# A change to a kernel

A Trainium2 kernel in raw Bass. Each change is traced through the code before it is run; then its result is given, and at the end why.

## The inputs

The reference program's inputs, by name, type and shape:

~~~text
x: float32 [2, 2048, 512]
ctx_1024: float32 [2, 128, 512]
mask_Bx1x1xS2_ik0: int32 [2, 1, 1, 128]
mask_1x1xSxS2_ik0: int32 [1, 1, 2048, 128]
g_xattn: float32 [1]
g_ffn: float32 [1]
L0_xattn_Wq: float32 [512, 512]
L0_xattn_bq: float32 [512]
L0_xattn_Wk: float32 [512, 512]
L0_xattn_bk: float32 [512]
L0_xattn_Wv: float32 [512, 512]
L0_xattn_bv: float32 [512]
L0_ffn_router: float32 [512, 8]
L0_ffn_experts_gate: float32 [8, 512, 256]
L0_ffn_experts_up: float32 [8, 512, 256]
L0_ffn_experts_down: float32 [8, 256, 512]
L0_ffn_shared_gate: float32 [512, 512]
L0_ffn_shared_up: float32 [512, 512]
L0_ffn_shared_down: float32 [512, 512]
~~~

## The kernel

This version passes the check below. Parts that the changes do not touch are left out, as marked.

~~~python
from contextlib import ExitStack
import concourse.bass as bass
import numpy as np
from concourse import mybir
F32, F16 = mybir.dt.float32, mybir.dt.float16
I32, U32 = mybir.dt.int32, mybir.dt.uint32
ALU = mybir.AluOpType
ACT = mybir.ActivationFunctionType
AX = mybir.AxisListType
P = 128
B, S, E = 2, 2048, 512
T = 128
H, D = 16, 32
NX, DX, DS, TOP = 8, 256, 512, 2
TOK = B * S
NT = TOK // P
EC = E // P
# ... lines 18 to 32 left out
def build(nc, x, ctx_t, pad, sub, gates, wq_t, wk_t, wv_t, bq, bk, bv, router, w_gu, w_down, s_gu, s_down, out):
# ... lines 34 to 42 left out
    with ExitStack() as ctx:
        def sb(name, shape, dt=F32):
            return ctx.enter_context(nc.sbuf_tensor(name, shape, dt))
        def sems(names):
            return [ctx.enter_context(nc.semaphore(n)) for n in names.split()]
        bank = [ctx.enter_context(nc.psum_tensor(f"bank{i}", [P, 512], F32)) for i in range(8)]
# ... lines 49 to 52 left out
        EXPERT_CHUNKS, DOWN_CHUNKS = NX * EC * 2 * DX // CH, NX * XD // CH
# ... lines 54 to 57 left out
        def slot(i):
            return weights[:, i * CH:(i + 1) * CH]
# ... lines 60 to 63 left out
        def shared_halves(i):
            return [gu[:, SHARED_AT + (2 * i + k) * CH:SHARED_AT + (2 * i + k + 1) * CH] for k in range(2)]
# ... lines 66 to 69 left out
        before = sb("before", [P, P], F16)
# ... lines 71 to 76 left out
        bq_s = sb("bq_s", [P, EC])
# ... lines 78 to 86 left out
        w_scale = sb("w_scale", [P, 6])
        w_back = sb("w_back", [P, 6])
# ... lines 89 to 112 left out
        k_t = carve(B * EC * T).rearrange("p (c b t) -> p c b t", b=B, c=EC)
        vaug = carve(B * H * (D + 1)).rearrange("p (b h d) -> p b h d", b=B, h=H)
        score = [carve(H * T) for _ in range(2)]
        wk_s = score[0].rearrange("p (c n) -> p c n", c=EC)
        wv_s = score[1].rearrange("p (c n) -> p c n", c=EC)
        probs_t = [carve(HG * T) for _ in range(2)]
# ... lines 119 to 125 left out
        q_t = [carve(E) for _ in range(2)]
        attn = carve(E)
        X1_AT = top[0]
        x1 = [carve(E) for _ in range(2)]
        xn2 = [carve(E) for _ in range(2)]
        MIXED_END = top[0]
        bv_s = attn
        ctx_s = arena[:, MIXED_END - 2 * E:MIXED_END].rearrange("p (c n) -> p c n", c=EC)
        x2t = [carve(E).bitcast(F16) for _ in range(2)]
        s_x1, s_t, s_base = carve(E), carve(DS), carve(E)
        s_h_hi, s_h_lo = carve(DS // 2).bitcast(F16), carve(DS // 2).bitcast(F16)
        MASKS_AT = top[0]
        sub_raw = carve(T).bitcast(I32)
        sub_bias = carve(T)
        mask_bias = [carve(T) for _ in range(2)]
        peaks_of = [carve(H) for _ in range(2)]
# ... lines 142 to 146 left out
        inv_sum = carve(H)
# ... lines 148 to 170 left out
        def by_expert(w):
            return w.rearrange("p (x n) -> p x n", n=XD)
        def down_raw(i):
            if i in (0, 3):
                return slot(EXPERT_CHUNKS)
            at = {1: DOWN_CHUNKS, 2: DOWN_CHUNKS - 1}[i] * CH
            return arena[:, at:at + CH]
        def down_halves(i):
            by_half = down[:, 2 * i * CH:2 * (i + 1) * CH].rearrange("p (x a n) -> p x a n", a=2, n=XD)
            return by_half[:, :, 0], by_half[:, :, 1]
# ... lines 181 to 216 left out
        small_in, kv_in, v_in, wq_in = sems("small_in kv_in v_in wq_in")
        shared_in, sdown_in, down_peak_in = sems("shared_in0 shared_in1"), *sems("sdown_in down_peak_in")
        expert_in, down_in = sems("expert_in0 expert_in1 expert_in2"), sems("down_in0 down_in1 down_in2 down_in3")
# ... lines 220 to 226 stand in the diff
        dve_passed, pool_passed, peak_step, peak_read = sems("dve_passed pool_passed peak_step peak_read")
        const_set, pool_set, peak_set, peak_moved, diag_ready, scale_set, prep_hi, prep_lo, kv_mm, kv_set, gate_set, router_hi, router_lo = sems(
            "const_set pool_set peak_set peak_moved diag_ready scale_set prep_hi prep_lo kv_mm kv_set gate_set router_hi router_lo")
        ln1_stats, ln1_mv, ln1_eps, ln1_std, ln1_norm, xn_ready = sems("ln1_stats ln1_mv ln1_eps ln1_std ln1_norm xn_ready")
        xt_done, hi_ready, lo_ready, q_done, q_ready = sems("xt_done hi_ready lo_ready q_done q_ready")
        sub_set, mask_half, mask_set = sems("sub_set mask_half mask_set")
        s_done, max_done, shift_done, exp_done, pt_done, pt_ready, av_done, neg_done = sems(
            "s_done max_done shift_done exp_done pt_done pt_ready av_done neg_done")
        inv_done, attn_done = sems("inv_done0 inv_done1"), sems("attn_done0 attn_done1")
        x1_ready, ln2_stats, ln2_mv, ln2_eps, ln2_std, xn2_ready = sems(
            "x1_ready ln2_stats ln2_mv ln2_eps ln2_std xn2_ready")
        x2t_done, x2t_hi_ready, x2t_ready, logits_done, logit_max, logit_shift, r_exp_done, r_inv_done, r_top_done = sems(
            "x2t_done x2t_hi_ready x2t_ready logits_done logit_max logit_shift r_exp_done r_inv_done r_top_done")
        r_idx_done, first_done, chosen_done, rank_done, at_row_done, row_f_done, row_ready, tok_ready, seen_done, seen_zero = sems(
            "r_idx_done first_done chosen_done rank_done at_row_done row_f_done row_ready tok_ready seen_done seen_zero")
        pass1_over, counts_done, scale_step, plan_step, plan_ready = sems(
            "pass1_over counts_done scale_step plan_step plan_ready")
        gt_done, g_hi_ready, g_lo_ready, gu_done, g_act_ready, g_h_ready, g_top_done, g_size_done, g_scale_done, g_h_hi_done, g_h_lo_done, g_ht_done, g_ht_ready, gd_done, g_y_ready = sems(
            "gt_done g_hi_ready g_lo_ready gu_done g_act_ready g_h_ready g_top_done g_size_done g_scale_done g_h_hi_done g_h_lo_done g_ht_done g_ht_ready gd_done g_y_ready")
        s_t_done, s_base_done = sems("s_t_done s_base_done")
        e_x1_here, e_y_here, e_out_done, e_c1_done, e_out_ready = sems("e_x1_here e_y_here e_out_done e_c1_done e_out_ready")
        f_idx_ready, fu_done, f_act_ready, f_h_ready, f_h_hi_done, f_h_lo_done, fd_done, f_c0_done, f_c1_done, f_c2_done, f_out_ready = sems(
            "f_idx_ready fu_done f_act_ready f_h_ready f_h_hi_done f_h_lo_done fd_done f_c0_done f_c1_done f_c2_done f_out_ready")
        def tile(J, v, lag, deep=2, span=2):
            return span * J + (v - lag), span // deep * J + (v - lag) // deep, (v - lag) % deep
        def live(n, total):
            return not isinstance(n, int) or 0 <= n < total
        def need(eng, sem, value):
            if not isinstance(value, int) or value > 0:
                eng.wait_ge(sem, value)
# ... lines 257 to 275 left out
        def group(n, k, of=EC):
            return n * of + k + 1
        RANK_AT = 64
        K_BANK = 2
        P_BANK, A_BANK, G_BANK, U_BANK = 4, 5, 6, 7
        LQ, LS = 2, 3
# ... lines 282 to 284 left out
        HEAD1, SPAN1 = 24, 2
# ... lines 286 to 289 left out
        SHARED_IT = 3
# ... lines 291 to 302 left out
        SHARED_HI, SDOWN_HI, SMALL_HI, EXPERT_HI, DOWN_HI = 1, 3, 4, 5, 5 + EXPERT_CHUNKS
        SHARED_LO, SDOWN_LO, EXPERT_LO, DOWN_LO = 1, 3, 4, 4 + EXPERT_CHUNKS
        ALL_HI, ALL_LO = DOWN_HI + DOWN_CHUNKS, DOWN_LO + DOWN_CHUNKS
# ... lines 306 to 433 left out
        def _(pool):
# ... lines 435 to 460 left out
            def rows_of(n, j, u):
                at = list_at(n, u)
                if isinstance(n, int) and n == 0:
                    pool.wait_ge(list_zero, 16)
# ... lines 465 to 471 left out
            def second_norm(n, u):
                hold(pool, pool_passed, (ln2_mv, n + 1))
                g.tensor_scalar(norm2[u][:, 0:1], mv2[u][:, 1:2], EPS, None, ALU.add).then_inc(ln2_eps, 1)
                pool.wait_ge(ln2_eps, n + 1)
                g.tensor_tensor(norm2[u][:, 1:2], norm2[u][:, 0:1], half_power[:, :], ALU.pow).then_inc(ln2_std, 1)
            def body(J, v):
                def shift(k):
                    n, j, u = tile(J, v, LS)
                    if live(n, NT):
                        pool.wait_ge(max_done, group(n, k))
                        sc = score[u].rearrange("p (h t) -> p h t", h=H)[:, k * HG:(k + 1) * HG, :]
# ... lines 483 to 488 stand in the diff
                        hold(pool, pool_passed, (sub_here, 16 * (j + 1)))
                        g.tensor_scalar(sub_bias, sub_raw, 0.0, MASKED, ALU.is_equal, ALU.mult).then_inc(sub_set, 1)
# ... lines 491 to 498 stand in the diff
                n, j, u = tile(J, v, LX1)
                if live(n, NT):
                    second_norm(n, u)
                n, j, u = tile(J, v, 0)
                if live(n, NT):
                    hold(pool, pool_passed, (ln1_mv, n + 1))
                    g.tensor_scalar(norm[u][:, 0:1], mv[u][:, 1:2], EPS, None, ALU.add).then_inc(ln1_eps, 1)
# ... lines 506 to 510 left out
                if live(n, NT):
                    rows_of(n, j, u)
            pipeline(pool, body, NT, LAST, head=HEAD1)
# ... lines 514 to 519 stand in the diff
                s, j, u = tile(J, v, 0, 4, SPAN2)
                if live(s, SLOTS):
                    hold(pool, pool_passed, (gt_done, s - 3), (id_here[u], 16 * (j + 1)))
                    g.indirect_dma_start(xg[u], None, xn_dram, bass.IndirectOffsetOnAxis(ap=id_in[u], axis=0)).then_inc(xg_here[u], 16)
            def body3(J, v):
# ... lines 525 to 534 left out
                if isinstance(n, int) and n == PAIRS - 1:
# ... lines 536 to 549 left out
        def _(act):
# ... lines 551 to 554 left out
            a.activation(ident16[:, :], ident[:, :], ACT.Copy).then_inc(gate_set, 1)
            act.wait_ge(scale_set, 1)
            a.activation(wq[:, 0, :], wq_raw, ACT.Copy, scale=w_scale[:, 0:1]).then_inc(prep_hi, 1)
            act.wait_ge(scale_set, 2)
            a.activation(router_w[:, 0], router_s[:, :, :], ACT.Copy, scale=w_scale[:, 4:5]).then_inc(router_hi, 1)
            def body(J, v):
                def take_probs(k):
                    n, j, u = tile(J, v, LV)
                    if live(n, NT):
                        act.wait_ge(pt_done, group(n, k))
                        need(act, av_done, group(n, k - 2))
                        a.activation(probs_t[k % 2], bank[P_BANK][:, :], ACT.Copy).then_inc(pt_ready, 1)
                def exponent(k):
                    n, j, u = tile(J, v, LS)
                    if live(n, NT):
# ... lines 570 to 584 stand in the diff
                    need(act, fd_done, j)
                    a.activation(s_h_hi, s_t, ACT.Copy, scale=1.0 / LO_UP).then_inc(f_h_hi_done, 1)
                take_probs(0)
                if isinstance(J, int) and SPAN1 * J + v == NT + LV - 1:
                    act.wait_ge(q_done, NT)
                    down_high(0)
                n, j, u = tile(J, v, 1)
                if live(n, NT):
                    act.wait_ge(ln1_norm, n + 1)
                    need(act, xt_done, n - 1)
                    a.activation(xn[u], x_in[u], ACT.Identity, scale=norm[u][:, 1:2], bias=norm[u][:, 2:3]).then_inc(xn_ready, 1)
                if isinstance(J, int):
                    midway(SPAN1 * J + v)
                else:
                    split_high(SPAN1 * J + v - HEAD1)
                take_probs(1)
                n, j, u = tile(J, v, LQ)
                if live(n, NT):
                    act.wait_ge(xt_done, n + 1)
                    need(act, q_done, n)
                    a.activation(x_hi, bank[0][:, :], ACT.Copy, scale=X_SCALE).then_inc(hi_ready, 1)
                exponent(0)
                n, j, u = tile(J, v, LR)
                if live(n, NT):
# ... lines 609 to 614 stand in the diff
                if live(n, NT):
                    act.wait_ge(x2t_done, n + 1)
                    need(act, logits_done, n - 1)
# ... lines 618 to 621 left out
                    a.activation(x2t[u][:, 0:E], bank[1][:, :], ACT.Copy, scale=X_SCALE).then_inc(x2t_hi_ready, 1)
                take_probs(3)
                n, j, u = tile(J, v, LG)
                if live(n, NT) and u == 1:
# ... lines 626 to 634 stand in the diff
                    act.wait_ge(neg_done, n + 1)
                    for h in range(H - HG, H):
# ... lines 637 to 644 stand in the diff
                if it == 0:
                    for i in range(2):
                        act.dma_start(slot(i), shared_src(i)).then_inc(shared_in[i], 16)
                    act.dma_start(sd_raw, s_down_flat).then_inc(sdown_in, 16)
                if it == 1:
                    for i in range(DOWN_CHUNKS):
                        act.dma_start(slot(3 + i), down_src(i)).then_inc(down_peak_in, 16)
                if it == 4:
                    lines = list_dram.rearrange("(p n) a -> p (n a)", p=P).rearrange("p (a n) -> p a n", a=LINE)
                    act.wait_ge(pool_set, 6)
                    act.dma_start(lines, zeros_i[:, :].unsqueeze(1).to_broadcast([P, LINE, LISTS // P])).then_inc(list_zero, 16)
                if it == 3:
                    act.wait_ge(prep_lo, 1)
# ... lines 658 to 663 left out
                if it == 9:
                    act.wait_ge(prep_lo, SDOWN_LO + 1)
                    for i in range(2):
# ... lines 667 to 682 stand in the diff
                act.wait_ge(prep_lo, DOWN_LO + (2 if i == 3 else 0))
                act.wait_ge(down_in[i], 16)
                a.activation(down_halves(i)[0], by_expert(down_raw(i)), ACT.Copy, scale=w_scale[:, 2:3]).then_inc(prep_hi, 1)
            def split_high(i):
                act.wait_ge(prep_lo, EXPERT_LO + i)
                a.activation(halves(i)[0], raw(i), ACT.Copy, scale=w_scale[:, 1:2]).then_inc(prep_hi, 1)
            def router_exp(n):
                act.wait_ge(logit_shift, n + 1)
                act.wait_ge(r_idx_done, n)
                a.activation(r_exp, bank[LOGIT_BANK[n]][:, 0:NX], ACT.Exp, scale=w_back[:, 4:5], bias=logit_neg, accum_out=r_sum).then_inc(r_exp_done, 1)
            def shared_tanh(j):
                act.wait_ge(fu_done, j + 1)
                act.wait_ge(f_h_lo_done, {J29: J29, J31: J29, J30: J31}[j])
                a.activation(t_of[j], bank[GATE_BANK[j]][:, :], ACT.Tanh, scale=half_back[:, :]).then_inc(f_act_ready, 1)
            def shared_high(j):
                act.wait_ge(f_h_ready, j + 1)
                act.wait_ge(fd_done, {J27: J27, J29: J29, J31: J29, J30: J31}[j])
                a.activation(h_of[j][0], t_of.get(j, s_t), ACT.Copy, scale=1.0 / LO_UP).then_inc(f_h_hi_done, 1)
# ... lines 701 to 779 left out
        def _(dve):
# ... lines 781 to 799 left out
            def scale_of(i, col, least=TINY):
# ... lines 801 to 807 left out
                d.reciprocal(w_scale[:, i:i + 1], w_back[:, i:i + 1]).then_inc(scale_step, 1)
# ... lines 809 to 811 left out
                d.tensor_scalar(w_back[:, i:i + 1], w_back[:, i:i + 1], back, None, ALU.mult)
                d.tensor_scalar(w_scale[:, i:i + 1], w_scale[:, i:i + 1], W_TOP, None, ALU.mult).then_inc(scale_set, 1)
# ... lines 814 to 819 left out
            def query_weights():
                dve.wait_ge(router_hi, 1)
                d.scalar_tensor_tensor(router_w[:, 1], router_s[:, :, :], w_scale[:, 4:5], router_w[:, 0], ALU.mult, ALU.subtract).then_inc(router_lo, 1)
                dve.wait_ge(prep_hi, 1)
                d.scalar_tensor_tensor(wq[:, 1, :], wq_raw, w_scale[:, 0:1], wq[:, 0, :], ALU.mult, ALU.subtract).then_inc(prep_lo, 1)
            def key_rows():
                dve.wait_ge(small_in, 96)
                dve.wait_ge(kv_mm, 1)
                for c in range(EC):
# ... lines 829 to 840 stand in the diff
            def body(J, v):
                def maxima(k):
                    n, j, u = tile(J, v, LS)
                    if live(n, NT):
                        hold(dve, dve_passed, (s_done, group(n, k)), (mask_set, n + 1), (pt_done, group(n - 2, k)))
                        for h in range(HG):
                            hh = k * HG + h
                            last = d.tensor_tensor_reduce(score[u][:, hh * T:(hh + 1) * T], bank[2 + k % 2][:, h * T:(h + 1) * T],
                                                          mask_bias[u], 1.0, LOWEST, ALU.add, ALU.max, peaks_of[u][:, hh:hh + 1])
                        last.then_inc(max_done, 1)
                hs = H // 2
                def normalise(half, lag):
                    n, j, u = tile(J, v, lag)
                    if live(n, NT):
                        av = bank[A_BANK][:, 0:hs * (D + 1)].rearrange("p (h d) -> p h d", h=hs)
                        inv = inv_sum[:, half * hs:(half + 1) * hs]
                        dve.wait_ge(av_done, group(n, 2 * half + 1))
                        d.reciprocal(inv, av[:, :, D]).then_inc(inv_done[half], 1)
                        dve.wait_ge(inv_done[half], n + 1)
                        d.tensor_tensor(attn[:, half * hs * D:(half + 1) * hs * D].rearrange("p (h d) -> p h d", h=hs), av[:, :, 0:D],
                                        inv.unsqueeze(2).to_broadcast([P, hs, D]), ALU.mult).then_inc(attn_done[half], 1)
# ... lines 862 to 967 left out
            def shared_base(j, at=G_BANK):
# ... lines 969 to 971 left out
                d.scalar_tensor_tensor(s_base, bank[at][:, :], f_back[:, :], s_x1, ALU.mult, ALU.add).then_inc(s_base_done, 1)
# ... lines 973 to 976 left out
            def whole_peaks(*ranges):
                dve.wait_ge(peak_step, peaks_taken[0])
                for col, a, b in ranges:
                    last = d.tensor_reduce(peak[:, col:col + 1], peak[:, a:b], AX.X, ALU.max)
                last.then_inc(peak_set, 1)
            def shared_low(i):
                dve.wait_ge(prep_hi, SHARED_HI + i + 1)
                hi, lo = shared_halves(i)
                d.scalar_tensor_tensor(lo, slot(i), w_scale[:, 5:6], hi, ALU.mult, ALU.subtract).then_inc(prep_lo, 1)
            def down_low(i):
                hi, lo = down_halves(i)
                dve.wait_ge(prep_hi, DOWN_HI + (0, 2, 1, 3)[i] + 1)
                d.scalar_tensor_tensor(lo, by_expert(down_raw(i)), w_scale[:, 2:3], hi, ALU.mult, ALU.subtract).then_inc(prep_lo, 1)
            def beside(it):
                if it == 0:
                    query_weights()
                if it == 1:
                    dve.wait_ge(shared_in[0], 16)
                    largest(1, slot(0))
# ... lines 996 to 1002 stand in the diff
                    all_peaks(2)
                    scale_of(5, 21, SMALL)
                if it == SHARED_IT + 3:
                    scale_of(3, 3, SMALL)
                    d.tensor_scalar(h_scale[:, :], w_scale[:, 5:6], 2.0 ** -32, None, ALU.mult)
                    d.tensor_scalar(half_back[:, :], w_back[:, 5:6], 0.5, None, ALU.mult)
                    link(d.tensor_scalar(f_back[:, :], w_back[:, 5:6], 2.0 ** 29, w_back[:, 3:4], ALU.mult, ALU.mult))
                    link(d.tensor_scalar(f_back[:, :], f_back[:, :], 2.0 ** 24, w_back[:, 5:6], ALU.mult, ALU.mult))
# ... lines 1011 to 1013 left out
            def midway(it):
                if it == SHARED_IT:
# ... lines 1016 to 1021 stand in the diff
                if it == SHARED_IT + 3:
                    shared_low(0)
                if it == SHARED_IT + 4:
                    shared_low(1)
                if it == SHARED_IT + 5:
                    dve.wait_ge(prep_hi, SDOWN_HI + 1)
                    d.scalar_tensor_tensor(swd[:, 1, :], sd_raw, w_scale[:, 3:4], swd[:, 0, :], ALU.mult, ALU.subtract).then_inc(prep_lo, 1)
                for i in DOWN_PEAKS.get(it, ()):
                    dve.wait_ge(down_peak_in, 16 * DOWN_CHUNKS)
                    largest(4 + i, slot(3 + i))
# ... lines 1032 to 1038 left out
            def split_low(i):
                hi, lo = halves(i)
                dve.wait_ge(prep_hi, EXPERT_HI + i + 1)
                d.scalar_tensor_tensor(lo, raw(i), w_scale[:, 1:2], hi, ALU.mult, ALU.subtract).then_inc(prep_lo, 1)
# ... lines 1043 to 1119 left out
            def shared_low_half(j):
                hi, lo = h_of[j]
# ... lines 1122 to 1164 left out
            d.scalar_tensor_tensor(x_lo, bank[TURN_BANK[N31]][:, :], X_SCALE, x_hi, ALU.mult, ALU.subtract).then_inc(x2t_ready, 1)
# ... lines 1166 to 1179 left out
            plan_rows()
            shared_low_half(J29)
            shared_act(J31)
# ... lines 1183 to 1193 stand in the diff
            def body2(J, v):
                s, j, u = tile(J, v, 2, 2, SPAN2)
                if live(s, SLOTS):
                    dve.wait_ge(g_h_hi_done, s + 1)
                    need(dve, g_ht_done, s - 1)
                    d.scalar_tensor_tensor(g_h_lo[u], g_h[u], g_scale[u], g_h_hi[u], ALU.mult, ALU.subtract).then_inc(g_h_lo_done, 1)
                s, j, u = tile(J, v, 0, 2, SPAN2)
                if live(s, SLOTS):
                    dve.wait_ge(g_hi_ready, s + 1)
                    need(dve, gu_done, s - 1)
                    d.scalar_tensor_tensor(g_lo[u], bank[u][:, :], X_SCALE, g_hi[u], ALU.mult, ALU.subtract).then_inc(g_lo_ready, 1)
                s, j, u = tile(J, v, 3, 2, SPAN2)
                size = g_size[(v - 3) % 4]
                if live(s, SLOTS):
                    dve.wait_ge(gd_done, s + 1)
                    need(dve, y_out[u], 16 * j)
                    d.tensor_scalar(g_y[u], bank[6 + u][:, :], size, w_back[:, 2:3], ALU.mult, ALU.mult).then_inc(g_y_ready, 1)
                s, j, u = tile(J, v, 1, 2, SPAN2)
                size = g_size[(v - 1) % 4]
                if live(s, SLOTS):
                    dve.wait_ge(g_act_ready, s + 1)
                    need(dve, g_h_lo_done, s - 1)
                    d.scalar_tensor_tensor(g_h[u], bank[2 + u][:, DX:2 * DX], w_back[:, 1:2], g_act[u], ALU.mult, ALU.mult).then_inc(g_h_ready, 1)
# ... lines 1217 to 1233 left out
            def body3(J, v):
# ... lines 1235 to 1239 left out
                if isinstance(n, int) and n == PAIRS - 1:
                    last_pair()
                if live(n, PAIRS):
# ... lines 1243 to 1248 left out
                    d.scalar_tensor_tensor(out_u[0], bank[6 + u][:, :], f_back[:, :], f_x1[u][0], ALU.mult, ALU.add).then_inc(f_c0_done, 1)
                    dve.wait_ge(f_y_here[u], 16 * B * TOP * (j + 1))
                    d.scalar_tensor_tensor(out_u[1], y[1][0], prob(1, 0), f_x1[u][1], ALU.mult, ALU.add).then_inc(f_c1_done, 1)
                    dve.wait_ge(f_c0_done, n + 1)
                    d.scalar_tensor_tensor(out_u[0], y[0][0], prob(0, 0), out_u[0], ALU.mult, ALU.add).then_inc(f_c2_done, 1)
                    dve.wait_ge(f_c1_done, n + 1)
                    d.scalar_tensor_tensor(out_u[1], y[1][1], prob(1, 1), out_u[1], ALU.mult, ALU.add).then_inc(f_out_ready, 1)
                    dve.wait_ge(f_c2_done, n + 1)
                    d.scalar_tensor_tensor(out_u[0], y[0][1], prob(0, 1), out_u[0], ALU.mult, ALU.add).then_inc(f_out_ready, 1)
# ... lines 1258 to 1260 left out
                    dve.wait_ge(f_h_lo_done, FIRST + n - 1)
                    d.scalar_tensor_tensor(f_h[u], bank[4 + u][:, :], h_scale[:, :], f_act[u], ALU.mult, ALU.mult).then_inc(f_h_ready, 1)
            def beside2(it):
# ... lines 1264 to 1270 stand in the diff
                    dve.wait_ge(s_base_done, J30 + 1)
                if it == 6:
                    rows_to_slots()
# ... lines 1274 to 1278 left out
        def _(pe):
            t = nc.tensor
            def transposes(dst, src, count):
                for c in range(count):
                    last = t.transpose(dst[:, c * P:(c + 1) * P], src[:, c * P:(c + 1) * P],
                                       (ident16 if src.dtype == F16 else ident)[:, :])
                return last
            def split_product(dst, hi, lo, w_hi, w_lo, chunks=EC):
                for c in range(chunks):
                    rows = slice(c * P, (c + 1) * P)
                    t.matmul(dst, hi[:, rows], w_hi(c), start=(c == 0), stop=False)
                    t.matmul(dst, hi[:, rows], w_lo(c), start=False, stop=False)
                    last = t.matmul(dst, lo[:, rows], w_hi(c), start=False, stop=(c == chunks - 1))
                return last
# ... lines 1293 to 1304 left out
            pe.wait_ge(kv_in, 32)
            for co in range(EC):
                for ci in range(EC):
# ... lines 1308 to 1320 stand in the diff
                at = (2 * c + part) * DS + dc * P
                return gu[:, bass.ds(SHARED_AT + (2 * (at // CH) + half) * CH + at % CH, P)]
            def shared_product(dst, x, part, dcs):
                for dc in dcs:
                    for c in range(EC):
# ... lines 1326 to 1329 left out
                        last = t.matmul(at, shared(c, part, 1, dc), x_hi_c, start=False, stop=(c == EC - 1))
                return last
            def shared_down(dst, h_hi, h_lo, chunks):
                for c in chunks:
                    hi, lo = h_hi[:, c * P:(c + 1) * P], h_lo[:, c * P:(c + 1) * P]
                    w_hi, w_lo, w_small = (swd[:, k, c * E:(c + 1) * E] for k in range(3))
                    t.matmul(dst, hi, w_hi, start=(c == 0), stop=False)
                    t.matmul(dst, hi, w_lo, start=False, stop=False)
                    last = t.matmul(dst, lo, w_small, start=False, stop=(c == DS // P - 1))
                return last
            def body(J, v):
                def scores(k):
                    n, j, u = tile(J, v, LS)
                    if live(n, NT):
                        pe.wait_ge(q_ready, n + 1)
                        need(pe, max_done, group(n, k - 1))
                        if it_is_first(n, k):
                            pe.wait_ge(kv_set, 1)
                        for c in range(EC):
                            for g in (k, k + 1):
                                rows = slice(g * D, (g + 1) * D)
                                mm = t.matmul(bank[2 + g % 2][:, c * T:(c + 1) * T], q_t[u][rows, c * P:(c + 1) * P],
                                              k_t[rows, c, u, :], start=True, stop=True)
                                if c == EC - 1:
                                    mm.then_inc(s_done, 1)
                def turn_probs(k):
                    n, j, u = tile(J, v, LV)
                    if live(n, NT):
                        pe.wait_ge(exp_done, group(n, k))
                        need(pe, pt_ready, group(n, k - 1))
                        transposes(bank[P_BANK], score[u][:, k * HG * T:(k + 1) * HG * T], HG).then_inc(pt_done, 1)
                def mix_values(k):
                    n, j, u = tile(J, v, LV)
                    if live(n, NT):
# ... lines 1364 to 1369 stand in the diff
                            pe.wait_ge(attn_done[0], n + 1)
                        for h in range(HG):
                            at = (k % 2 * HG + h) * (D + 1)
                            last = t.matmul(bank[A_BANK][:, at:at + D + 1], probs_t[k % 2][:, h * P:(h + 1) * P],
                                            vaug[:, u, k * HG + h, :], start=True, stop=True)
                        last.then_inc(av_done, 1)
                def queries(chunks):
                    n, j, u = tile(J, v, LQ)
                    if live(n, NT):
                        pe.wait_ge(lo_ready, n + 1)
                        if it_is_first(n, chunks[0]):
                            pe.wait_ge(prep_lo, 1)
                        for co in chunks:
                            dst = bank[0][:, co * P:(co + 1) * P]
                            for ci in range(EC):
                                at = ci * E + co * P
                                xs = slice(ci * P, (ci + 1) * P)
                                t.matmul(dst, wq[:, 0, at:at + P], x_hi[:, xs], start=(ci == 0), stop=False)
                                t.matmul(dst, wq[:, 0, at:at + P], x_lo[:, xs], start=False, stop=False)
                                last = t.matmul(dst, wq[:, 1, at:at + P], x_hi[:, xs], start=False, stop=(ci == EC - 1))
                        if chunks[-1] == EC - 1:
                            last.then_inc(q_done, 1)
                def shared_up(half):
                    n, j, u = tile(J, v, LU + half)
                    if live(n, NT) and u == 1:
                        if half == 0:
                            pe.wait_ge(x2t_ready, n + 1)
                            need(pe, f_h_ready, j)
                            if isinstance(j, int) and j == 0:
                                pe.wait_ge(prep_lo, SHARED_LO + 2)
                        shared_product(bank[U_BANK], x2t[u], 1, (2 * half, 2 * half + 1))
                def shared_rest(half):
                    n, j, u = tile(J, v, LG)
                    if live(n, NT) and u == 1:
                        if half == 0:
                            need(pe, s_base_done, j)
                        last = shared_product(bank[G_BANK], x2t[u], 0, (2 * half, 2 * half + 1))
                        if half == 1:
                            last.then_inc(fu_done, 1)
                    n, j, u = tile(J, v, LD)
                    if live(n, NT) and u == 1:
                        if half == 0:
                            pe.wait_ge(f_h_lo_done, j + 1)
                            if isinstance(j, int) and j == 0:
                                pe.wait_ge(prep_lo, SDOWN_LO + 1)
                                pe.wait_ge(prep_hi, SMALL_HI + 1)
                        last = shared_down(bank[G_BANK][:, :], s_h_hi, s_h_lo, (2 * half, 2 * half + 1))
# ... lines 1417 to 1422 stand in the diff
                    turn_peaks(3)
                if isinstance(J, int) and SPAN1 * J + v == EXPERT_IT + 2:
                    pe.wait_ge(peak_read, 3)
                shared_up(1)
                mix_values(0)
                turn_probs(1)
                n, j, u = tile(J, v, LQ)
                if live(n, NT):
# ... lines 1431 to 1436 stand in the diff
                scores(2)
                shared_rest(1)
                n, j, u = tile(J, v, LX2)
# ... lines 1440 to 1449 left out
                if isinstance(J, int) and SPAN1 * J + v == EXPERT_IT + 1:
# ... lines 1451 to 1461 left out
                if live(n6, NT):
                    if it_is_first(n6, 0):
                        pe.wait_ge(router_lo, 1)
                    last = split_product(bank[1][:, 0:NX], x2t[u6][:, 0:E], x2t[u6][:, E:2 * E],
                                         lambda c: router_w[:, 0, c, :], lambda c: router_w[:, 1, c, :])
# ... lines 1467 to 1474 stand in the diff
            def turn_rows(n):
                pe.wait_ge(xn2_ready, n + 1)
# ... lines 1477 to 1494 left out
            pe.wait_ge(q_ready, NT)
# ... lines 1496 to 1533 left out
            def body2(J, v):
# ... lines 1535 to 1555 left out
                s, j, u = tile(J, v, 3, 2, SPAN2)
                if live(s, SLOTS):
                    e = pe.value_load(slot_expert[0:1, bass.ds(s, 1)], min_val=0, max_val=NX - 1)
# ... lines 1559 to 1565 stand in the diff
            def body3(J, v):
                n, j, u = tile(J, v, 1)
                if live(n, PAIRS):
                    pe.wait_ge(f_x_here[u], 16 * (j + 1))
                    pe.wait_ge(f_h_ready, FIRST + n - 1)
                    for part in range(2):
                        last = shared_product(bank[2 + 2 * part + u], f_x[u], part, range(DS // P))
                    last.then_inc(fu_done, 1)
# ... lines 1574 to 1629 left out
~~~

## The check

Each version is built for the chip and then run in the instruction-level simulator with its race detector on. The run must end, and the outputs must be finite and agree with the reference within bounds. A version can fail by a data race, a semaphore race, a deadlock, NaN or inf, wrong values, a read of memory that it has not written, or a refusal by the build. The simulator fills memory that was never written with NaN and refuses most reads of bytes that still belong to an earlier tile.

## Change 1, to the kernel above

~~~diff
--- before.py
+++ after.py
@@ -220,7 +220,7 @@
         x_here, res_here, xn2_out, x1_out, rows_out = (
             sems(f"{n}0 {n}1") for n in ("x_here", "res_here", "xn2_out", "x1_out", "rows_out"))
         x2t_out, s_x1_here, s_base_out, sp_passed = sems("x2t_out s_x1_here s_base_out sp_passed")
-        sub_here, list_zero = sems("sub_here list_zero")
+        sub_here, list_zero, low_here = sems("sub_here list_zero low_here")
         id_here, xg_here = (sems(f"{n}0 {n}1 {n}2 {n}3") for n in ("id_here", "xg_here"))
         y_out = sems("y_out0 y_out1")
         f_x_here, f_x1_here, f_y_here, f_out_done = (sems(f"{n}0 {n}1") for n in ("f_x_here", "f_x1_here", "f_y_here", "f_out_done"))
@@ -483,6 +483,7 @@
                         mx = peaks_of[u][:, k * HG:(k + 1) * HG].unsqueeze(2).to_broadcast([P, HG, T])
                         g.tensor_tensor(sc, sc, mx, ALU.subtract).then_inc(shift_done, 1)
                 shift(0)
+                shift(1)
                 n, j, u = tile(J, v, LS - 1)
                 if live(n, NT):
                     if u == 0:
@@ -491,8 +492,6 @@
                     pool.wait_ge(sub_set, j + 1)
                     need(pool, max_done, group(n - 2, EC - 1))
                     g.tensor_tensor(mask_bias[u], sub_bias, pad_keep[:, u, :], ALU.mult).then_inc(mask_half, 1)
-                shift(1)
-                if live(n, NT):
                     pool.wait_ge(mask_half, n + 1)
                     g.tensor_tensor(mask_bias[u], mask_bias[u], pad_bias[:, u, :], ALU.add).then_inc(mask_set, 1)
                 shift(2)
@@ -514,6 +513,9 @@
             second_norm(N31, 1)
             for n in (N28, N29, N30, N31):
                 rows_of(n, n // 2, n % 2)
+            pool.wait_ge(prep_hi, DOWN_HI + 3)
+            hi, lo = down_halves(1)
+            g.scalar_tensor_tensor(lo, by_expert(down_raw(1)), w_scale[:, 2:3], hi, ALU.mult, ALU.subtract).then_inc(low_here, 1)
             pool.sem_inc(pass1_over, 1)
             pool.wait_ge(pass1_over, 5)
             def body2(J, v):
@@ -570,15 +572,6 @@
                         act.wait_ge(shift_done, group(n, k, EC - 1))
                         sc = score[u][:, k * HG * T:(k + 1) * HG * T]
                         a.activation(sc, sc, ACT.Exp).then_inc(exp_done, 1)
-                def queries_back():
-                    n, j, u = tile(J, v, LQ)
-                    if live(n, NT):
-                        act.wait_ge(q_done, n + 1)
-                        need(act, s_done, group(n - 2, EC - 1))
-                        for c in range(EC):
-                            last = a.activation(q_t[u][:, c * P:(c + 1) * P], bank[0][:, c * P:(c + 1) * P], ACT.Identity,
-                                                scale=w_back[:, 0:1], bias=bq_s[:, c:c + 1])
-                        last.then_inc(q_ready, 1)
                 n, j, u = tile(J, v, LD)
                 if live(n, NT) and u == 1:
                     act.wait_ge(f_h_ready, j + 1)
@@ -609,6 +602,8 @@
                     act.wait_ge(logit_shift, n + 1)
                     need(act, r_idx_done, n)
                     a.activation(r_exp, bank[1][:, 0:NX], ACT.Exp, scale=w_back[:, 4:5], bias=logit_neg, accum_out=r_sum).then_inc(r_exp_done, 1)
+                if isinstance(J, int):
+                    later_on(SPAN1 * J + v)
                 exponent(1)
                 take_probs(2)
                 n, j, u = tile(J, v, LX2)
@@ -626,9 +621,6 @@
                     act.wait_ge(fu_done, j + 1)
                     need(act, f_h_lo_done, j)
                     a.activation(s_t, bank[G_BANK][:, :], ACT.Tanh, scale=half_back[:, :]).then_inc(f_act_ready, 1)
-                early = isinstance(J, int) and SPAN1 * J + v <= SHARED_IT + 5
-                if early:
-                    queries_back()
                 exponent(2)
                 n, j, u = tile(J, v, LS)
                 if live(n, NT):
@@ -637,8 +629,14 @@
                         sc = score[u][:, h * T:(h + 1) * T]
                         last = a.activation(sc, sc, ACT.Exp, bias=peaks_neg[:, h - H + HG:h - H + HG + 1])
                     last.then_inc(exp_done, 1)
-                if not early:
-                    queries_back()
+                n, j, u = tile(J, v, LQ)
+                if live(n, NT):
+                    act.wait_ge(q_done, n + 1)
+                    need(act, s_done, group(n - 2, EC - 1))
+                    for c in range(EC):
+                        last = a.activation(q_t[u][:, c * P:(c + 1) * P], bank[0][:, c * P:(c + 1) * P], ACT.Identity,
+                                            scale=w_back[:, 0:1], bias=bq_s[:, c:c + 1])
+                    last.then_inc(q_ready, 1)
             def load_expert(i):
                 act.dma_start(raw(i), expert_src(i)).then_inc(expert_in[expert_group(i)], 16)
             def beside(it):
@@ -667,16 +665,19 @@
                         load_expert(i)
                 if it == SPREAD_IT:
                     act.wait_ge(scale_set, 6)
+                at_end(it)
             def midway(it):
                 if it == SHARED_IT + 3:
                     act.wait_ge(scale_set, 3)
                     a.activation(shared_halves(0)[0], slot(0), ACT.Copy, scale=w_scale[:, 5:6]).then_inc(prep_hi, 1)
+            def later_on(it):
+                if it == SHARED_IT + 3:
+                    a.activation(shared_halves(1)[0], slot(1), ACT.Copy, scale=w_scale[:, 5:6]).then_inc(prep_hi, 1)
+            def at_end(it):
                 if it == SHARED_IT + 4:
-                    a.activation(shared_halves(1)[0], slot(1), ACT.Copy, scale=w_scale[:, 5:6]).then_inc(prep_hi, 1)
-                if it == SHARED_IT + 5:
                     act.wait_ge(scale_set, 4)
                     a.activation(swd[:, 0, :], sd_raw, ACT.Copy, scale=w_scale[:, 3:4]).then_inc(prep_hi, 1)
-                if it == SHARED_IT + 6:
+                if it == SHARED_IT + 5:
                     act.wait_ge(prep_hi, SDOWN_HI + 1)
                     a.activation(swd[:, 2, :], swd[:, 0, :], ACT.Copy, scale=1.0 / LO_UP).then_inc(prep_hi, 1)
             def down_high(i):
@@ -829,12 +830,10 @@
                     last = d.tensor_scalar(k_t[:, c], bank[K_BANK + c][:, 0:B * T].rearrange("p (b t) -> p b t", b=B),
                                            bk_s[:, c:c + 1], float(D) ** -0.5, ALU.add, ALU.mult)
                 last.then_inc(kv_set, 1)
-            def value_rows():
-                dve.wait_ge(kv_mm, 2)
-                for b in range(B):
-                    last = d.tensor_tensor(vaug[:, b, :, 0:D], bank[6 + b][:, :].rearrange("p (h d) -> p h d", h=H),
-                                           bv_s.rearrange("p (h d) -> p h d", h=H), ALU.add)
-                last.then_inc(kv_set, 1)
+            def value_rows(b):
+                dve.wait_ge(kv_mm, 2 + b)
+                d.tensor_tensor(vaug[:, b, :, 0:D], bank[6 + b][:, :].rearrange("p (h d) -> p h d", h=H),
+                                bv_s.rearrange("p (h d) -> p h d", h=H), ALU.add).then_inc(kv_set, 1)
             dve.wait_ge(gate_set, 2)
             dve.wait_ge(const_set, 11)
             dve.wait_ge(seen_zero, 1)
@@ -996,7 +995,7 @@
                 if it == 2:
                     key_rows()
                 if it == 3:
-                    value_rows()
+                    value_rows(0)
                 if it == SHARED_IT + 1:
                     top_peaks(2)
                 if it == SHARED_IT + 2:
@@ -1016,6 +1015,7 @@
                     dve.wait_ge(shared_in[1], 16)
                     largest(2, slot(1))
                 if it == SHARED_IT + 1:
+                    value_rows(1)
                     dve.wait_ge(sdown_in, 16)
                     largest(3, sd_raw)
                     whole_peaks((21, 1, 3))
@@ -1183,11 +1183,11 @@
             plan_experts()
             shared_low_half(J31)
             shared_act(J30)
-            down_low(2)
             dve.wait_ge(s_x1_here, 16 * (J29 + 1))
             dve.wait_ge(s_base_done, J27 + 1)
             last_base(J29, attn, s_x1)
             shared_low_half(J30)
+            down_low(2)
             dve.wait_ge(f_h_lo_done, J31 + 1)
             last_base(J31, x1[1], x2t[1].bitcast(F32))
             dve.wait_ge(pass1_over, 5)
@@ -1264,7 +1264,6 @@
                 if it == 0:
                     dve.wait_ge(f_h_lo_done, J30 + 1)
                     last_base(J30, x1[0], s_t)
-                    down_low(1)
                 if it == 1:
                     down_low(3)
                 if it == 2:
@@ -1308,13 +1307,13 @@
                     last = t.matmul(bank[K_BANK + co][:, 0:B * T], wk_s[:, ci, co * P:(co + 1) * P], ctx_s[:, ci, :],
                                     start=(ci == 0), stop=(ci == EC - 1))
             last.then_inc(kv_mm, 1)
-            def values():
+            def values(b, chunks):
                 pe.wait_ge(v_in, 16)
-                for b in range(B):
-                    for ci in range(EC):
-                        last = t.matmul(bank[6 + b][:, :], ctx_s[:, ci, b * T:(b + 1) * T], wv_s[:, ci, :],
-                                        start=(ci == 0), stop=(ci == EC - 1))
-                last.then_inc(kv_mm, 1)
+                for ci in chunks:
+                    last = t.matmul(bank[6 + b][:, :], ctx_s[:, ci, b * T:(b + 1) * T], wv_s[:, ci, :],
+                                    start=(ci == 0), stop=(ci == EC - 1))
+                if chunks[-1] == EC - 1:
+                    last.then_inc(kv_mm, 1)
             def it_is_first(n, k):
                 return isinstance(n, int) and n == 0 and k == 0
             def shared(c, part, half, dc):
@@ -1364,6 +1363,8 @@
                         pe.wait_ge(pt_ready, group(n, k))
                         if it_is_first(n, k):
                             pe.wait_ge(kv_set, 2)
+                        if isinstance(n, int) and n == 1 and k == 0:
+                            pe.wait_ge(kv_set, 3)
                         if k == 0:
                             need(pe, attn_done[1], n)
                         if k == EC // 2:
@@ -1417,6 +1418,8 @@
                         if half == 1:
                             last.then_inc(fd_done, 1)
                 turn_probs(0)
+                if isinstance(J, int) and SPAN1 * J + v == 4:
+                    values(1, range(2, EC))
                 scores(0)
                 shared_up(0)
                 if isinstance(J, int) and SPAN1 * J + v == EXPERT_IT + 1:
@@ -1431,6 +1434,8 @@
                     pe.wait_ge(xn_ready, n + 1)
                     need(pe, q_ready, n)
                     transposes(bank[0], xn[u], EC).then_inc(xt_done, 1)
+                if isinstance(J, int) and SPAN1 * J + v == 3:
+                    values(1, range(0, 2))
                 shared_rest(0)
                 mix_values(1)
                 turn_probs(2)
@@ -1467,8 +1472,9 @@
                     last.then_inc(logits_done, 1)
             def beside(it):
                 if it == 2:
-                    values()
+                    values(0, range(EC))
                 if it == SHARED_IT + 1:
+                    pe.wait_ge(kv_set, 3)
                     turn_peaks(2)
                 if it == SHARED_IT + 2:
                     spread_peaks(2)
@@ -1559,7 +1565,8 @@
                     pe.wait_ge(g_ht_ready, s + 1)
                     need(pe, g_y_ready, s - 1)
                     if isinstance(s, int) and s == 0:
-                        pe.wait_ge(prep_lo, ALL_LO)
+                        pe.wait_ge(prep_lo, ALL_LO - 1)
+                        pe.wait_ge(low_here, 1)
                     split_product(bank[6 + u][:, :], g_ht[:, 0:DX], g_ht[:, DX:2 * DX],
                                   lambda c: down[:, bass.ds(e * (2 * XD) + c * E, E)],
                                   lambda c: down[:, bass.ds(e * (2 * XD) + (XD + c * E), E)], DX // P).then_inc(gd_done, 1)
~~~

### Trace

1. The hunks, in order.
 - Semaphore `low_here` is added.
 - Pool body: `shift(1)` moves ahead of the mask block (`score`, `mask_bias`, `mask_half`).
 - Pool tail: the low half of `down` chunk 1 is formed there, waiting on `prep_hi` and incrementing `low_here`.
 - ACT: `queries_back` goes inline at the end of every body (`bank[0]`, `q_t`, `q_ready`).
 - ACT: `shared_halves(1)` moves to `later_on(6)`, `swd[:, 0]` to `at_end(7)`, `swd[:, 2]` to `at_end(8)`.
 - DVE: `value_rows(b)` is split, b=0 in `beside(3)` and b=1 in `midway(4)`.
 - DVE: `down_low(2)` moves later and `down_low(1)` is removed.
 - PE: `values(b, chunks)` is split over iterations 2, 3 and 4 (`bank[6]`, `bank[7]`, `kv_mm`), with waits on `kv_set` 3, `prep_lo` `ALL_LO - 1` and `low_here` 1.

2. Pool mask order. `shift(1)` waits `max_done, group(n, 1)` for the tile at lag 3; the mask block serves the next tile. Does that maximum need the delayed mask? `maxima` waits `(mask_set, n + 1)` for its own tile, set one iteration earlier. At iteration 3, tile 0 uses mask 0, formed in iteration 2. The mask block's wait is `group(n - 2, EC - 1)`, a tile before the one in `shift`. No cycle. The in-place add still follows `pool.wait_ge(mask_half, n + 1)`. This closes.

3. `queries_back` at the end in the early iterations. Does PE need `q_ready` before it can feed `exponent(2)`? PE's turn at lag LQ=2 does `need(pe, q_ready, n)`. At iteration 5, n=3 and it asks for 3, that is tiles 0 to 2; tile 2 is written back at the end of ACT's iteration 4. ACT's exponents of iteration 4 need PE scores of iteration 4, which lie before PE's iteration 5. In the last position `act.wait_ge(q_done, n + 1)` needs PE's queries of the same iteration, and the printed score waits on `q_ready, n + 1` belong to a tile written back one iteration before. No printed edge runs backwards. `bq_s` and `w_back[:, 0:1]` are constants, the latter behind the first `scale_set` wait.

4. `prep_hi` numbering. Iteration 6 `midway` gives 2, `later_on(6)` gives 3, `at_end(7)` gives 4, `at_end(8)` gives 5. The constants agree: `SHARED_HI` 1 makes `shared_low(0)` wait 2 and `shared_low(1)` wait 3; `SDOWN_HI + 1` is 4; `SMALL_HI + 1` is 5; experts start from 5. Does `later_on(6)` lack a wait? It follows `act.wait_ge(scale_set, 3)` on the same queue in `midway(6)`. That scale comes from peaks which DVE took after `dve.wait_ge(shared_in[1], 16)`, so `slot(1)` has landed. `at_end(7)` waits `scale_set` 4, given by `scale_of(3, 3, SMALL)` in DVE's `beside(6)`. `swd[:, 2]` reads `swd[:, 0]` behind its own wait for 4. DVE's small-weight low half at `midway(8)` waits 4, available from the end of ACT's iteration 7. The load at it == 9 still waits `prep_lo` 4. This closes.

5. `values` on PE. `values(0, range(EC))` at beside 2 brings `kv_mm` to 2; `values(1, range(0, 2))` in iteration 3 opens the group in `bank[7]` with `start=(ci == 0)`; `values(1, range(2, EC))` in iteration 4 ends it and makes `kv_mm` 3. Does anything reset bank 7's written-bits in between? The Trainium skill's PSUM page says a `first_mm` clears the whole bank in its quadrants. Printed work in the gap writes `bank[0]`, 2, 3 and 4; the shared products (banks 6, 7) are behind `x2t_ready`, for tiles not yet that far. Then `bank[7]` is complete when `kv_mm` reaches 3.

6. Operand lifetimes. `wv_s` is `score[1]`, first overwritten by `maxima(0)` of tile 1 at iteration 4. Can this precede the last read? `maxima` waits `s_done`, raised by scores which PE issues after `values(1, range(2, EC))`; the TensorEngine page says matmuls start and complete in program order. `ctx_s` takes `2 * E` = 1024 words ending at `MIXED_END`, exactly the two `xn2` buffers. `xn2[0]` for tile 0 needs attention, thus `av_done` from PE matmuls after both `values` parts. Ordered.

7. `bv_s = attn`. `value_rows(1)` reads it in DVE's `midway(4)`. Does `normalise` for tile 0 write `attn` earlier? It waits `av_done, group(0, 1)`, that is `mix_values(1)`, in the iteration that LV gives. LV's value and the DVE body that places `midway` beside `normalise` are in lines left out. If `normalise(0, ...)` runs in iteration 4 ahead of `midway`, V of batch 1 is wrong. Nothing printed shows that order; this remains a risk.

8. Readers of V. Tile 0 reads `vaug[:, 0]` behind `kv_set` 2, set by DVE's `beside(3)`. Tile 1 waits `kv_set` 3, set in `midway(4)` and asked for an iteration after tile 0. `value_rows(1)` waits `kv_mm` 3; PE gets there at iteration 4 after only `turn_probs(0)`, whose `exp_done` comes from the exponents of the score tile. `turn_peaks(2)` in PE's `beside(4)` waits `kv_set` 3, and DVE reaches `midway(4)` before its own `beside(4)`. No cycle.

9. Chunk 1 on Pool. The operands `down`, the arena, `w_scale` and `hi` are all SBUF, so the rule against PSUM on GpSimd is kept; the Trainium skill does not say whether this instruction form exists there. `DOWN_HI + 3` matches `(0, 2, 1, 3)[1] + 1`. `hi`, the raw load and the scale are all behind ACT's `down_high(1)`, which waited for them. Counts: DVE now makes chunks 0, 2, 3, so `prep_lo` ends at `DOWN_LO` + 3. DOWN_CHUNKS is 4, since `down_raw` and `down_in` name four, so that is `ALL_LO - 1`. PE adds `low_here` 1. No printed wait still asks for `ALL_LO`.

10. Does writing the low half earlier, before `pass1_over`, meet a live reader? With `down_high(1)` finished, its interleaved hi blocks of the same chunk are already written, and the raw load had to find its own place free. The exact base of `down` is left out. `pool.sem_inc(pass1_over, 1)` is a sequencer action and does not tell that the arithmetic ended, but the consumer waits `low_here`. Readers and writers after `pass1_over` already had to tolerate the old `down_low(1)` running in `beside2(0)`.

11. Waiting cycles in the tail. Pool now needs `down_high(1)` before it signals `pass1_over`; ACT's tail is left out, so its position there cannot be read. `down_low(2)` still comes second, so `down_high(3)` waiting `DOWN_LO + 2` keeps its meaning. It now follows `shared_low_half(J30)`, which needs ACT's `shared_high(J30)`; a cycle exists only if ACT has `down_high(3)` before that. DVE uses chunk 3 in `beside2(1)`, which suggests a later place but does not prove it.

12. Weighing. All printed counts, banks and orders close. What is left is a possible hang in the tail and a possible overwrite of `bv_s`, both hanging on lines left out, neither shown. The riskiest new access is `values(1, ...)` reading `wv_s` during iteration 4, closed by the PE order ahead of `scores(0)` and the `s_done` wait in `maxima`. The forecast is a pass.

Verdict before the run: it passes the check (chance of passing: 75 in 100).

### Result

The version was refused by the build.

~~~text
ValueError: I-1756: Engine Pool is invalid for TensorScalarPtr instruction. Must be DVE. A scalar_tensor_tensor runs only on the Vector engine (DVE), and the compiler refuses the program. Use nc.vector.scalar_tensor_tensor
  line 1634, in kernel: build(nc, *args, out)
  line 433, in build: @block.gpsimd
  line 518, in _: g.scalar_tensor_tensor(lo, by_expert(down_raw(1)), w_scale[:, 2:3], hi, ALU.mult, ALU.subtract).then_inc(low_here, 1)
~~~

## Trying a fix

The message refuses `g.scalar_tensor_tensor(lo, by_expert(down_raw(1)), ...)`, line 518 in the Pool block: the form, built as TensorScalarPtr, runs only on DVE. The change set this off by moving the low half of chunk 1 from `down_low(1)` on DVE to Pool unchanged. Step 9 left the form open and step 12 passed over it. Every other printed `scalar_tensor_tensor` is on `d`. A repair that stays on Pool can form raw times scale minus `hi` with forms used there. `shift` already uses `g.tensor_tensor` with a broadcast operand, so two of them serve: a product in place over the float32 raw chunk, whose ACT reader is behind `DOWN_HI + 3`, then the subtraction. The second reads the first's result, so it needs a wait, and PE must count two increments of `low_here`.

~~~diff
--- before.py
+++ after.py
@@ -516,5 +516,7 @@
             pool.wait_ge(prep_hi, DOWN_HI + 3)
             hi, lo = down_halves(1)
-            g.scalar_tensor_tensor(lo, by_expert(down_raw(1)), w_scale[:, 2:3], hi, ALU.mult, ALU.subtract).then_inc(low_here, 1)
+            g.tensor_tensor(down_raw(1), down_raw(1), w_scale[:, 2:3].to_broadcast([P, CH]), ALU.mult).then_inc(low_here, 1)
+            pool.wait_ge(low_here, 1)
+            g.tensor_tensor(lo, by_expert(down_raw(1)), hi, ALU.subtract).then_inc(low_here, 1)
             pool.sem_inc(pass1_over, 1)
             pool.wait_ge(pass1_over, 5)
@@ -1567,5 +1569,5 @@
                     if isinstance(s, int) and s == 0:
                         pe.wait_ge(prep_lo, ALL_LO - 1)
-                        pe.wait_ge(low_here, 1)
+                        pe.wait_ge(low_here, 2)
                     split_product(bank[6 + u][:, :], g_ht[:, 0:DX], g_ht[:, DX:2 * DX],
                                   lambda c: down[:, bass.ds(e * (2 * XD) + c * E, E)],
~~~

Both instructions use the Pool form of `shift`, and the float32 product is kept before the subtraction, so the values should match. The wait at 1 orders the pair and the wait at 2 guards PE. New risks are the float16 operand beside a float32 one on Pool, and the write over the raw chunk. The refusal also hid any tail deadlock or overwrite of `bv_s`, which rest on lines left out. A pass is somewhat likelier than not. Chance of passing: 66 in 100.

The patched version failed with a data race.

~~~text
RaceCondition: Single-core race (core 0)
READ(arena) without proper synchronization with prior op WRITE(arena) which is DVE instruction #87, but this READ is only synchronized with DVE instructions through #86.
Prior Instruction I-3898 : DVE TensorTensor wait:S[inv_done0]>=1 out=[dt.float32@arena_set+13856:[[23552, 128], [1, 256]]] in=[dt.float32@bank5_set:[[512, 128], [33, 8], [1, 32]], dt.float32@arena_set+20080:[[23552, 128], [1, 8], [0, 32]]] op=AluOpType.mult  update:S[attn_done0]++1
Current Instruction I-3900 : DVE TensorTensor wait:S[kv_mm]>=3 out=[dt.float32@arena_set+3600:[[23552, 128], [33, 16], [1, 32]]] in=[dt.float32@bank7_set:[[512, 128], [1, 512]], dt.float32@arena_set+13856:[[23552, 128], [1, 512]]] op=AluOpType.add  update:S[kv_set]++1
~~~

### A second try, on top of the first

The build now accepts Pool's form: the first fault is gone and another, which it hid, shows. I-3898, DVE #87, writes 256 words at `arena_set+13856`, the first half of `attn`, after `inv_done0` reaches 1: `normalise` of half 0, tile 0. I-3900 waits `kv_mm` 3 and reads 512 words there as `bv_s`, which is `attn`: `value_rows(1)`. The change put it in `midway(4)`, behind that write. This is the risk of step 7. A wait would only hand it overwritten biases, so the read has to come first. Inside `normalise`, ahead of its `av_done` wait, the order holds wherever the call stands. PE raises `kv_mm` 3 before the `mix_values(1)` which that wait asks for, and the reciprocal's `inv_done0` then orders the write behind the read.

~~~diff
--- before.py
+++ after.py
@@ -856,4 +856,6 @@
                         av = bank[A_BANK][:, 0:hs * (D + 1)].rearrange("p (h d) -> p h d", h=hs)
                         inv = inv_sum[:, half * hs:(half + 1) * hs]
+                        if isinstance(n, int) and n == 0 and half == 0:
+                            value_rows(1)
                         dve.wait_ge(av_done, group(n, 2 * half + 1))
                         d.reciprocal(inv, av[:, :, D]).then_inc(inv_done[half], 1)
@@ -1018,5 +1020,4 @@
                     largest(2, slot(1))
                 if it == SHARED_IT + 1:
-                    value_rows(1)
                     dve.wait_ge(sdown_in, 16)
                     largest(3, sd_raw)
~~~

The biases are read before either half of `attn` is written, and `kv_set` still counts 1, 2, 3 in DVE order. The new wait asks PE for less than the `av_done` wait behind it, so it adds no cycle, and the two waits for `kv_set` 3 are met earlier than before. What stays open is the tail: the Pool product over the raw chunk and the later `down_low(2)`, which this run did not reach as far as the message shows. Chance of passing: 74 in 100.

The patched version passed the check.

The run confirms both repairs together: Pool forms the low half of chunk 1 with two `tensor_tensor` instructions, and `value_rows(1)` reads `bv_s` before `normalise` writes `attn`. The patch cures both faults for the check; it was not run on a chip. It gives up the place in `midway(4)`, the single-instruction form and the raw values of chunk 1. Neither hunk was shown to pass alone.

## Why change 1 failed

The engine alone decides the first fault: the build's message limits `scalar_tensor_tensor` to the Vector engine. Waits, counts and operand memories play no part. Before the change `down_low(1)` issued the same arithmetic through `d.`.

The second fault is one of lifetime. `bv_s = attn` gives two uses one place, so every read of the biases must come before the first write of the attention result. Before the change `value_rows()` did both batches in DVE's `beside(3)`, ahead of tile 0's `normalise`. Splitting it left batch 1's read for the next iteration, where that write already stood in front of it. Queue order on one engine does not help when the reader is queued second, and `kv_mm` speaks only for the product in bank 7, not for the biases.

On a chip. The build refuses this version, so no program exists and nothing reaches a chip.

The trace in hindsight. Step 9 went wrong. It raised whether this instruction form exists on Pool and then closed on memory space and counts, so legality was assumed from operands in SBUF. Every other printed `scalar_tensor_tensor` is issued through `d.`, while the printed Pool arithmetic uses `g.tensor_scalar` and `g.tensor_tensor`. That pattern was a warning, though not proof. Step 12 then dropped the open question.

Step 7 asked the right question about `bv_s = attn`, and the run of the first try answered it: half 0 of `normalise` for tile 0 did come before `value_rows(1)`. Step 12 knew of this risk and still forecast a pass. The tail hang of step 11 did not appear; the patched version passed with `down_low(2)` in its later place. Step 9's counts stand as well: `prep_lo` still ends at `ALL_LO - 1`, and the patched version only raises the count of `low_here` to 2 for its two instructions.

To carry over. When an instruction moves to another engine, check that the operation itself exists on that engine, apart from its operands and semaphores; `scalar_tensor_tensor` is refused on Pool. When a read moves later, check every other name of the place it reads: `bv_s` was also `attn`, and a risk left open on such an alias should weigh in the forecast.
